# Tensor-engine schedule of the recurrence phase: score matmuls issued one step earlier, with their operand waits rearranged

A Trainium2 kernel in raw Bass, reviewed for correctness before it was run.

## The reference

~~~python
import numpy as np
import jax
import jax.numpy as jnp
def _softmax(x, axis=-1):
    return jax.nn.softmax(x, axis=axis)
def _gelu(x):
    return jax.nn.gelu(x, approximate=True)
def _silu(x):
    return jax.nn.silu(x)
def _sigmoid(x):
    return jax.nn.sigmoid(x)
def _layernorm(x, axis=-1, eps=1e-05):
    m = jnp.mean(x, axis=axis, keepdims=True)
    v = jnp.var(x, axis=axis, keepdims=True)
    return (x - m) / jnp.sqrt(v + eps)
def _scatter_add(tgt, idx, src, axis=0):
    return tgt.at[idx].add(src)
def _segment_sum(src, seg, n):
    return jax.ops.segment_sum(src, seg, n)
kernel_name = 'mk_macaron_d1_jaxref_r2_b5610b'
def setup_inputs(seed: int=0):
    np.random.seed(seed)
    _w = jnp.asarray
    def _L0_attn_setup():
        import jax, jax.numpy as jnp
        import numpy as np
        N_HIDDEN = 512
        N_HEADS = 16
        HEAD_DIM = N_HIDDEN // N_HEADS
        KERNEL = 4
        GN_EPS = 1e-05
        def _short_conv_1d(x, weight):
            F, K = weight.shape
            xp = jnp.pad(x, ((0, 0), (K - 1, 0), (0, 0)))
            shifts = jnp.stack([xp[:, i:i + x.shape[1], :] for i in range(K)], axis=-1)
            return jnp.sum(shifts * weight[None, None, :, :], axis=-1)
        key = jax.random.key(seed)
        ks = jax.random.split(key, 16)
        B, S = (4, 2048)
        H, Hd = (N_HEADS, N_HIDDEN)
        sc = 0.02
        inp = {'x': jax.random.normal(ks[0], (B, S, Hd), dtype=jnp.float32), 'Wq': jax.random.normal(ks[1], (Hd, Hd), dtype=jnp.float32) * sc, 'bq': jnp.zeros((Hd,), jnp.float32), 'Wk': jax.random.normal(ks[2], (Hd, Hd), dtype=jnp.float32) * sc, 'bk': jnp.zeros((Hd,), jnp.float32), 'Wv': jax.random.normal(ks[3], (Hd, Hd), dtype=jnp.float32) * sc, 'bv': jnp.zeros((Hd,), jnp.float32), 'q_conv': jax.random.normal(ks[4], (Hd, KERNEL), dtype=jnp.float32) * sc, 'k_conv': jax.random.normal(ks[5], (Hd, KERNEL), dtype=jnp.float32) * sc, 'v_conv': jax.random.normal(ks[6], (Hd, KERNEL), dtype=jnp.float32) * sc, 'Wa': jax.random.normal(ks[7], (Hd, H), dtype=jnp.float32) * sc, 'ba': jnp.zeros((H,), jnp.float32), 'Wb': jax.random.normal(ks[8], (Hd, H), dtype=jnp.float32) * sc, 'bb': jnp.zeros((H,), jnp.float32), 'Wg': jax.random.normal(ks[9], (Hd, Hd), dtype=jnp.float32) * sc, 'bg': jnp.zeros((Hd,), jnp.float32), 'gn_scale': jnp.ones((Hd,), jnp.float32), 'gn_bias': jnp.zeros((Hd,), jnp.float32), 'Wo': jax.random.normal(ks[10], (Hd, Hd), dtype=jnp.float32) * sc, 'bo': jnp.zeros((Hd,), jnp.float32)}
        return inp
    _L0_attn_in = _L0_attn_setup()
    def _L0_ffn_setup():
        import jax, jax.numpy as jnp
        import numpy as np
        DIM = 512
        def _reference_tuple_inner(x, W_r, W_k, W_v, mu_r, mu_k):
            B, T, C = x.shape
            x_prev = jnp.concatenate([jnp.zeros((B, 1, C), x.dtype), x[:, :-1, :]], axis=1)
            xr = mu_r * x + (1.0 - mu_r) * x_prev
            xk = mu_k * x + (1.0 - mu_k) * x_prev
            r = jax.nn.sigmoid(jnp.einsum('btc,dc->btd', xr, W_r))
            k = jnp.einsum('btc,dc->btd', xk, W_k)
            k_act = jnp.square(jax.nn.relu(k))
            out = r * jnp.einsum('btc,dc->btd', k_act, W_v)
            new_state = x[:, -1, :]
            return (out, new_state)
        key = jax.random.key(seed)
        ks = jax.random.split(key, 6)
        B, T, C = (8, 1024, DIM)
        x = jax.random.normal(ks[0], (B, T, C), dtype=jnp.float32)
        s = 1.0 / np.sqrt(C)
        W_r = jax.random.uniform(ks[1], (C, C), jnp.float32, -s, s)
        W_k = jax.random.uniform(ks[2], (C, C), jnp.float32, -s, s)
        W_v = jax.random.uniform(ks[3], (C, C), jnp.float32, -s, s)
        mu_r = jax.random.uniform(ks[4], (C,), jnp.float32)
        mu_k = jax.random.uniform(ks[5], (C,), jnp.float32)
        return {'x': x, 'W_r': W_r, 'W_k': W_k, 'W_v': W_v, 'mu_r': mu_r, 'mu_k': mu_k}
    _L0_ffn_in = _L0_ffn_setup()
    _d = {'L0_attn_x': _L0_attn_in['x'], 'L0_attn_Wq': _L0_attn_in['Wq'], 'L0_attn_bq': _L0_attn_in['bq'], 'L0_attn_Wk': _L0_attn_in['Wk'], 'L0_attn_bk': _L0_attn_in['bk'], 'L0_attn_Wv': _L0_attn_in['Wv'], 'L0_attn_bv': _L0_attn_in['bv'], 'L0_attn_q_conv': _L0_attn_in['q_conv'], 'L0_attn_k_conv': _L0_attn_in['k_conv'], 'L0_attn_v_conv': _L0_attn_in['v_conv'], 'L0_attn_Wa': _L0_attn_in['Wa'], 'L0_attn_ba': _L0_attn_in['ba'], 'L0_attn_Wb': _L0_attn_in['Wb'], 'L0_attn_bb': _L0_attn_in['bb'], 'L0_attn_Wg': _L0_attn_in['Wg'], 'L0_attn_bg': _L0_attn_in['bg'], 'L0_attn_gn_scale': _L0_attn_in['gn_scale'], 'L0_attn_gn_bias': _L0_attn_in['gn_bias'], 'L0_attn_Wo': _L0_attn_in['Wo'], 'L0_attn_bo': _L0_attn_in['bo'], 'L0_ffn_W_r': _L0_ffn_in['W_r'], 'L0_ffn_W_k': _L0_ffn_in['W_k'], 'L0_ffn_W_v': _L0_ffn_in['W_v'], 'L0_ffn_mu_r': _L0_ffn_in['mu_r'], 'L0_ffn_mu_k': _L0_ffn_in['mu_k']}
    _x0 = _d['L0_attn_x']
    _d['L0_attn_x'] = jax.random.normal(jax.random.fold_in(jax.random.key(seed), 1), (8, 1024, 512), dtype=_x0.dtype)
    del _x0
    return _d
def reference(L0_attn_x, L0_attn_Wq, L0_attn_bq, L0_attn_Wk, L0_attn_bk, L0_attn_Wv, L0_attn_bv, L0_attn_q_conv, L0_attn_k_conv, L0_attn_v_conv, L0_attn_Wa, L0_attn_ba, L0_attn_Wb, L0_attn_bb, L0_attn_Wg, L0_attn_bg, L0_attn_gn_scale, L0_attn_gn_bias, L0_attn_Wo, L0_attn_bo, L0_ffn_W_r, L0_ffn_W_k, L0_ffn_W_v, L0_ffn_mu_r, L0_ffn_mu_k):
    def _L0_attn_ref(x, Wq, bq, Wk, bk, Wv, bv, q_conv, k_conv, v_conv, Wa, ba, Wb, bb, Wg, bg, gn_scale, gn_bias, Wo, bo):
        import jax, jax.numpy as jnp
        import numpy as np
        N_HIDDEN = 512
        N_HEADS = 16
        HEAD_DIM = N_HIDDEN // N_HEADS
        KERNEL = 4
        GN_EPS = 1e-05
        def _short_conv_1d(x, weight):
            F, K = weight.shape
            xp = jnp.pad(x, ((0, 0), (K - 1, 0), (0, 0)))
            shifts = jnp.stack([xp[:, i:i + x.shape[1], :] for i in range(K)], axis=-1)
            return jnp.sum(shifts * weight[None, None, :, :], axis=-1)
        B, S, _ = x.shape
        h, d = (N_HEADS, HEAD_DIM)
        q = jax.nn.silu(_short_conv_1d(x @ Wq + bq, q_conv)).reshape(B, S, h, d)
        q = q / (jnp.linalg.norm(q, axis=-1, keepdims=True) + 1e-06)
        k = jax.nn.silu(_short_conv_1d(x @ Wk + bk, k_conv)).reshape(B, S, h, d)
        k = k / (jnp.linalg.norm(k, axis=-1, keepdims=True) + 1e-06)
        v = jax.nn.silu(_short_conv_1d(x @ Wv + bv, v_conv)).reshape(B, S, h, d)
        alpha = jax.nn.sigmoid(x @ Wa + ba)
        beta = jax.nn.sigmoid(x @ Wb + bb)
        out_gate = jax.nn.silu(x @ Wg + bg)
        qT = jnp.transpose(q, (1, 0, 2, 3))
        kT = jnp.transpose(k, (1, 0, 2, 3))
        vT = jnp.transpose(v, (1, 0, 2, 3))
        aT = jnp.transpose(alpha, (1, 0, 2))
        bT = jnp.transpose(beta, (1, 0, 2))
        def _step(Sst, inputs):
            q_t, k_t, v_t, a_t, b_t = inputs
            a = a_t[:, :, None, None]
            b = b_t[:, :, None, None]
            Sk = jnp.einsum('bhde,bhe->bhd', Sst, k_t)
            delta_gated = v_t - a_t[:, :, None] * Sk
            update = b * jnp.einsum('bhd,bhe->bhde', delta_gated, k_t)
            Sst = a * Sst + update
            o_t = jnp.einsum('bhde,bhe->bhd', Sst, q_t)
            return (Sst, o_t)
        S0 = jnp.zeros((B, h, d, d), dtype=x.dtype)
        _, outs = jax.lax.scan(_step, S0, (qT, kT, vT, aT, bT))
        outs = jnp.transpose(outs, (1, 0, 2, 3)).reshape(B, S, N_HIDDEN)
        g = outs.reshape(B, S, h, d)
        mu = jnp.mean(g, axis=(1, 3), keepdims=True)
        var = jnp.mean(jnp.square(g), axis=(1, 3), keepdims=True) - jnp.square(mu)
        g = (g - mu) * jax.lax.rsqrt(var + GN_EPS)
        y = g.reshape(B, S, N_HIDDEN) * gn_scale + gn_bias
        return out_gate * y @ Wo + bo
    def _L0_ffn_ref(x, W_r, W_k, W_v, mu_r, mu_k):
        import jax, jax.numpy as jnp
        import numpy as np
        DIM = 512
        def _reference_tuple_inner(x, W_r, W_k, W_v, mu_r, mu_k):
            B, T, C = x.shape
            x_prev = jnp.concatenate([jnp.zeros((B, 1, C), x.dtype), x[:, :-1, :]], axis=1)
            xr = mu_r * x + (1.0 - mu_r) * x_prev
            xk = mu_k * x + (1.0 - mu_k) * x_prev
            r = jax.nn.sigmoid(jnp.einsum('btc,dc->btd', xr, W_r))
            k = jnp.einsum('btc,dc->btd', xk, W_k)
            k_act = jnp.square(jax.nn.relu(k))
            out = r * jnp.einsum('btc,dc->btd', k_act, W_v)
            new_state = x[:, -1, :]
            return (out, new_state)
        return _reference_tuple_inner(x, W_r, W_k, W_v, mu_r, mu_k)[0]
    x = L0_attn_x
    x = x + 0.5 * _L0_ffn_ref(_layernorm(x, axis=-1), L0_ffn_W_r, L0_ffn_W_k, L0_ffn_W_v, L0_ffn_mu_r, L0_ffn_mu_k)
    x = x + _L0_attn_ref(_layernorm(x, axis=-1), L0_attn_Wq, L0_attn_bq, L0_attn_Wk, L0_attn_bk, L0_attn_Wv, L0_attn_bv, L0_attn_q_conv, L0_attn_k_conv, L0_attn_v_conv, L0_attn_Wa, L0_attn_ba, L0_attn_Wb, L0_attn_bb, L0_attn_Wg, L0_attn_bg, L0_attn_gn_scale, L0_attn_gn_bias, L0_attn_Wo, L0_attn_bo)
    x = x + 0.5 * _L0_ffn_ref(_layernorm(x, axis=-1), L0_ffn_W_r, L0_ffn_W_k, L0_ffn_W_v, L0_ffn_mu_r, L0_ffn_mu_k)
    return x
_drawn_inputs = setup_inputs
def setup_inputs(seed=0):
    import zlib
    import numpy as np
    out = dict(_drawn_inputs(seed))
    spreads = {'L0_attn_bq': (0.0, 0.8),
     'L0_attn_bk': (0.0, 0.8),
     'L0_attn_bv': (0.0, 0.8),
     'L0_attn_ba': (0.0, 2.0),
     'L0_attn_bb': (0.0, 0.8),
     'L0_attn_bg': (0.0, 0.8),
     'L0_attn_gn_scale': (1.0, 0.6),
     'L0_attn_gn_bias': (0.0, 0.742),
     'L0_attn_bo': (0.0, 0.1)}
    factors = {'L0_attn_Wa': 8.0, 'L0_attn_Wb': 8.0, 'L0_ffn_W_r': 3.182, 'L0_ffn_mu_r': 6.516}
    for name, (base, spread) in spreads.items():
        noise = np.random.default_rng([zlib.crc32(name.encode()), seed]).standard_normal(out[name].shape)
        drawn = base * np.exp(spread * noise) if base else spread * noise
        out[name] = jnp.asarray(drawn.astype(out[name].dtype))
    for name, factor in factors.items():
        out[name] = (out[name] * factor).astype(out[name].dtype)
    return out
~~~

## The kernel before

This version passed the check below.

Parts that the change does not touch are left out, as marked.

~~~python
from contextlib import ExitStack
import concourse.bass as bass
from concourse import mybir
F32 = mybir.dt.float32
F32R = mybir.dt.float32r
ALU = mybir.AluOpType
ACT = mybir.ActivationFunctionType
P = 128
C = 512
KT = C // P
B, S = 8, 1024
TOK = 512
NT = B * S // TOK
TPB = S // TOK
H, HD = 16, 32
HG = P // HD
CH = 32
NCH = S // CH
CPT = TOK // CH
TAPS = 4
LN_EPS = 1e-5
NQ, NK_, NV = range(3)
K_DECAY, K_BETA, K_QNORM, K_KNORM, K_QDECAY, K_KDECAY = range(6)
# ... lines 24 to 29 left out
def product(nc, out, w_hi, w_lo, m, x_hi, x_lo, width=P, tiles=range(KT)):
    terms = [(w, x) for w, x in ((w_hi, x_hi), (w_hi, x_lo), (w_lo, x_hi))]
    last = None
    for k in tiles:
        for n, (w, x) in enumerate(terms):
            last = nc.tensor.matmul(out, w[:, k, m * width:(m + 1) * width], x[:, k, :],
                                    start=(k == 0 and n == 0), stop=(k == KT - 1 and n == 2))
    return last
def build_identity(nc, pool, ident, done):
# ... lines 39 to 42 left out
def ffn_phase(nc, tag, src, dst, w_dram, mu_dram):
    with ExitStack() as ctx:
        def sb(name, shape, dt=F32):
            return ctx.enter_context(nc.sbuf_tensor(f"{tag}_{name}", shape, dt))
        def sem(name):
            return nc.alloc_semaphore(f"{tag}_{name}")
        W = {n: (sb(f"w{n}h", [P, KT, C], F32R), sb(f"w{n}l", [P, KT, C], F32R)) for n in "rkv"}
# ... lines 50 to 72 left out
        ps_mean = ctx.enter_context(nc.psum_tensor(f"{tag}_mean", [P, TOK], F32))
        ps_rstd = ctx.enter_context(nc.psum_tensor(f"{tag}_rstd", [P, TOK], F32))
        ring = [ctx.enter_context(nc.psum_tensor(f"{tag}_ring{n}", [P, TOK], F32)) for n in range(6)]
# ... lines 76 to 127 left out
        def _(dve):
            PER = 2
# ... lines 130 to 286 left out
        def _(pool):
# ... lines 288 to 292 left out
            def slot(t, more):
# ... lines 294 to 297 left out
                for m in range(KT):
                    pool.wait_ge(v_used, KT * t + m + 1)
                    added = nc.gpsimd.tensor_tensor(out[:, m, :], gate[:, m, :], xres[:, m, :], ALU.add)
                    if m == KT - 1:
                        added.then_inc(out_ready, 1)
                    elif not more:
                        added.then_inc(out_piece, 1)
            build_identity(nc, pool, ident[:], ident_step)
# ... lines 306 to 381 left out
        def _(pe):
# ... lines 383 to 412 left out
            def first_var():
                for i in range(2):
                    pe.wait_ge(squares0, i + 1)
                    for j in range(KT):
                        last = nc.tensor.matmul(ps_rstd[:, j:j + 1], half2[:, i, j * P:(j + 1) * P], mean_w[:, 0:1],
                                                start=(i == 0 and j == 0), stop=True, skip_group_check=True)
                last.then_inc(var_done, 1)
            def first_r():
# ... lines 421 to 465 left out
def attn_in_phase(nc, tag, src, streams, coeffs, last_decay, gate_dram, w_dram, wab_dram, bias_dram, ab_bias_dram, conv_dram):
    with ExitStack() as ctx:
        def sb(name, shape, dt=F32):
            return ctx.enter_context(nc.sbuf_tensor(f"{tag}_{name}", shape, dt))
        def pb(name):
            return ctx.enter_context(nc.psum_tensor(f"{tag}_ps_{name}", [P, TOK], F32))
        def sem(name):
            return nc.alloc_semaphore(f"{tag}_{name}")
        HROWS = slice(2 * H, 4 * H)
        BROWS = slice(4 * H, 6 * H)
        W = {n: (sb(f"w{n}h", [P, KT, C], F32R), sb(f"w{n}l", [P, KT, C], F32R)) for n in "qkvg"}
# ... lines 477 to 530 left out
        D_STEPS, D_UNITS, P_STEPS, P_UNITS = TAPS + 1, 8, 2 * TAPS, 4
        COEFF_DMAS = 16 * 7
# ... lines 533 to 780 left out
        def _(act):
# ... lines 782 to 787 left out
            def high(t, s):
                act.wait_ge(norm_step, t + 1)
                if not isinstance(t, int) or t > 1:
                    act.wait_ge(group_done, 16 * (t - 1))
                nc.scalar.activation(xh[s][:], xc[:], ACT.Copy).then_inc(x_high, 1)
# ... lines 793 to 823 left out
            def slot(t, s, more):
# ... lines 825 to 827 left out
                for u in range(12):
# ... lines 829 to 831 left out
                    if u == 4:
# ... lines 833 to 836 left out
                        nc.scalar.activation(beta[HROWS, :], ps_ab[BROWS, :], ACT.Sigmoid,
                                             bias=ab_bias[BROWS, :]).then_inc(beta_ready, 1)
                    if more and u == 7:
                        deviation(t + 1)
                    if more and u == 10:
                        high(t + 1, 1 - s)
                act.wait_ge(heads_summed, 8 * t + 8)
# ... lines 844 to 869 left out
        def _(pe):
# ... lines 871 to 889 left out
            def slot(t, s, more):
# ... lines 891 to 894 left out
                for u in range(16):
                    j, m = divmod(u, KT)
                    if m == 0:
                        pe.wait_ge(w_split["qkvg"[j]], 1)
                    if more and u == 1:
                        mean(t + 1)
                    if u < 4:
# ... lines 902 to 907 left out
                    if 5 <= u < 13:
                        head_sums(t, u - 5)
                    if more and u == 7:
                        var(t + 1)
                    if more and u == 11:
                        spread_rstd(t + 1)
            pe.wait_ge(ready, 1)
# ... lines 915 to 922 left out
DELTA, IN_BLOCK, OFF_BLOCK = range(3)
BLOCK = 4
PAIRS = B // 2
G = 2 * KT
def recurrence_masks():
# ... lines 928 to 930 left out
    return np.stack([np.tile(k, (1, G)) for k in kinds], axis=1).astype(np.float32)
def recurrence_phase(nc, tag, streams, coeffs, last_decay, masks_dram, o_all, parts):
    with ExitStack() as ctx:
        def sb(name, shape, dt=F32):
            return ctx.enter_context(nc.sbuf_tensor(f"{tag}_{name}", shape, dt))
        def pb(name, width):
            t = ctx.enter_context(nc.psum_tensor(f"{tag}_ps_{name}", [P, G * width * CH], F32))
            return t[:].rearrange("p (g w i) -> p g w i", g=G, i=CH)
        def sem(name):
            return nc.alloc_semaphore(f"{tag}_{name}")
# ... lines 941 to 962 left out
        z_t, z, u = sb("z_t", tile), sb("z", tile), sb("u", tile)
        ps_scores, ps_a, ps_tg, ps_f, ps_f2 = pb("scores", 2), pb("a", 2), pb("tg", 2), pb("f", 2), pb("f2", 2)
        ps_end = pb("end", 2)
        ps_chain = pb("chain", 4)
        stat_done = sem("stat_done")
        masks_loaded, state_zero, pe_turns, sp_turns = sem("masks_loaded"), sem("state_zero"), sem("pe_turns"), sem("sp_turns")
        early_loaded, late_loaded = [sem("early0"), sem("early1")], [sem("late0"), sem("late1")]
        qk_loaded, end_loaded = sem("qk"), sem("end_loaded")
        kb_ready, dmat_ready, dnorm_ready = sem("kb"), sem("dmat"), sem("dnorm")
        dpair_ready, kbt_ready, gqk_ready, kw_ready = sem("dpair"), sem("kbt"), sem("gqk"), sem("kw")
        scores_done, apair_ready, aint_ready, pt_ready, t2_ready = (
            sem("scores_done"), sem("apair"), sem("aint"), sem("pt"), sem("t2"))
        a_squared, a2t_ready, g_ready = sem("a_squared"), sem("a2t"), sem("g")
# ... lines 976 to 980 left out
        read_done, zt_ready, z_ready = sem("read_done"), sem("zt"), sem("zr")
        solved, u_ready, wrote, o_ready, state_ready = sem("solved"), sem("ur"), sem("wrote"), sem("o"), sem("state_new")
        STEPS = NCH * PAIRS
        EARLY_LOADS, LATE_LOADS = 16 * (HG + 1), 16 * (HG + 1)
# ... lines 985 to 1000 left out
        def load_qk(eng, p, c):
            eng.dma_start(qk_pe[:].rearrange("p b s g i -> p b (s g i)"),
                          chunk_rows(p, c)[:, :, 0:2 * KT * CH]).then_inc(qk_loaded, 16)
        block = ctx.enter_context(nc.Block())
        @block.sync
        def _(sp):
# ... lines 1007 to 1020 left out
            def slot(p, c):
                n = c * PAIRS + p
                more = (lambda ahead: not isinstance(n, int) or n + ahead < STEPS)
                if more(3):
                    sp.wait_ge(scores_done, n + 3)
# ... lines 1026 to 1042 left out
        def _(pool):
            mul = ALU.mult
            def scale(m, s, loads):
                pool.wait_ge(early_loaded[s], EARLY_LOADS * loads)
                if not isinstance(m, int) or m > 0:
                    pool.wait_ge(scores_done, m)
                    pool.wait_ge(kbt_ready, m)
                nc.gpsimd.tensor_tensor(kb[:], k_in[s][:].rearrange("p b g i -> p (b g) i"),
                                        early[s][:, K_BETA].rearrange("p b g i -> p (b g) i"), mul).then_inc(kb_ready, 1)
            def scale_more(m, s, s4):
                pool.wait_ge(dmat_ready, m + 1)
                if not isinstance(m, int) or m > 0:
                    pool.wait_ge(pt_ready, m)
                nc.gpsimd.tensor_tensor(d_norm[:], dmat[:].unsqueeze(1).to_broadcast(pair),
                                        early[s][:, K_QNORM:K_KNORM + 1].rearrange("p k b g i -> p k (b g) i"),
                                        mul).then_inc(dnorm_ready, 1)
                pool.wait_ge(dnorm_ready, m + 1)
                if not isinstance(m, int) or m > 0:
                    pool.wait_ge(apair_ready, m)
                nc.gpsimd.tensor_tensor(d_pair[:], d_norm[:, 1].unsqueeze(1).to_broadcast(pair),
                                        masks[:, IN_BLOCK:OFF_BLOCK + 1, :].rearrange("p w (g i) -> p w g i", i=CH),
                                        mul).then_inc(dpair_ready, 1)
                pool.wait_ge(kbt_ready, m + 1)
                if not isinstance(m, int) or m > 3:
                    pool.wait_ge(kwp_ready, m - 3)
                nc.gpsimd.tensor_tensor(kwp_next[s4][:, 0], kb_t[:], dmat[:, :, CH - 1:CH].to_broadcast(tile), mul).then_inc(kw_ready, 1)
            def first_inverse(m):
                pool.wait_ge(apair_ready, m + 1)
                if not isinstance(m, int) or m > 0:
                    pool.wait_ge(tf_ready, m)
                nc.gpsimd.tensor_tensor(tg[:, 0], masks[:, DELTA, :].rearrange("p (g i) -> p g i", i=CH), a_pair[:, 0],
# ... lines 1074 to 1079 left out
            def decay_qk(m, s, loads):
                pool.wait_ge(late_loaded[s], LATE_LOADS * loads)
                if not isinstance(m, int) or m > 0:
                    pool.wait_ge(read_done, m)
                nc.gpsimd.tensor_tensor(gqk[:].rearrange("p w (b g) i -> p w b (g i)", b=2),
# ... lines 1085 to 1099 left out
            def slot(p, c):
                n = c * PAIRS + p
                more = (lambda ahead: not isinstance(n, int) or n + ahead < STEPS)
                if more(3):
                    scale(n + 3, (p + 1) % 2, c * 2 + (p + 3) // 2 + 1)
# ... lines 1105 to 1117 left out
        def _(dve):
            tr = nc.vector.transpose
            def scans(m, s, loads):
                dve.wait_ge(early_loaded[s], EARLY_LOADS * loads)
                if not isinstance(m, int) or m > 0:
                    dve.wait_ge(kw_ready, m)
                    dve.wait_ge(dnorm_ready, m)
# ... lines 1125 to 1128 left out
            def triangles(m, s):
                dve.wait_ge(scores_done, m + 1)
                dve.wait_ge(dpair_ready, m + 1)
                if not isinstance(m, int) or m > 0:
                    dve.wait_ge(a_squared, m)
                    dve.wait_ge(g_ready, m)
# ... lines 1135 to 1139 left out
                dve.wait_ge(kw_ready, m + 1)
                nc.vector.tensor_tensor(kwp_next[s][:, 1], ps_scores[:, :, 0, :], d_norm[:, 0], ALU.mult).then_inc(pt_ready, 1)
            def inverse(n):
                dve.wait_ge(f4_done, n + 1)
# ... lines 1144 to 1156 left out
            def after_a(m):
                dve.wait_ge(a_squared, m + 1)
                if not isinstance(m, int) or m > 0:
                    dve.wait_ge(tg_done, m)
                    dve.wait_ge(tf_ready, m)
                tr(a2_t[:], ps_a[:, :, 0, :]).then_inc(a2t_ready, 1)
                nc.vector.tensor_tensor(tg[:, 1], a_pair[:, 1], ps_a[:, :, 1, :], ALU.subtract).then_inc(g_ready, 1)
            def after_f(m):
                dve.wait_ge(f_squared, m + 1)
                if not isinstance(m, int) or m > 0:
                    dve.wait_ge(f2_squared, m)
                    dve.wait_ge(y2_ready, m)
                nc.vector.tensor_tensor(yf[:, 0], tf[:, 0], ps_f[:, :, 0, :], ALU.subtract).then_inc(y1_ready, 1)
                tr(f2_t[:], ps_f[:, :, 1, :]).then_inc(f2t_ready, 1)
            def after_tg(m):
                dve.wait_ge(tg_done, m + 1)
                dve.wait_ge(t2_ready, m + 1)
                dve.wait_ge(g_ready, m + 1)
                if not isinstance(m, int) or m > 0:
                    dve.wait_ge(f_squared, m)
                    dve.wait_ge(y1_ready, m)
                nc.vector.tensor_tensor(tf[:], tg[:], both(ps_tg), ALU.add).then_inc(tf_ready, 1)
                dve.wait_ge(tf_ready, m + 1)
                tr(f_t[:], tf[:, 1]).then_inc(ft_ready, 1)
            def after_f2(m):
                dve.wait_ge(f2_squared, m + 1)
                if not isinstance(m, int) or m > 0:
                    dve.wait_ge(f4_done, m)
                tr(f4_t[:], ps_f2[:, :, 1, :]).then_inc(f4t_ready, 1)
                dve.wait_ge(y1_ready, m + 1)
                if not isinstance(m, int) or m > 0:
                    dve.wait_ge(inv_ready, m)
                nc.vector.tensor_tensor(y2[:], yf[:, 0], ps_f2[:, :, 0, :], ALU.add).then_inc(y2_ready, 1)
            def turn_state(n, p):
                if not isinstance(n, int) or n > 1:
                    dve.wait_ge(state_ready, n - 1)
                    dve.wait_ge(read_done, n)
                tr(state_t[:], state_of(p)).then_inc(state_t_ready, 1)
            def new_state(n, p):
                dve.wait_ge(o_ready, n + 1)
                dve.wait_ge(sdec_ready, n + 1)
                nc.vector.tensor_tensor(state_of(p), s_decayed[:], ps_chain[:, :, 0, :], ALU.add).then_inc(state_ready, 1)
            nc.vector.memset(state[:], 0.0).then_inc(state_zero, 1)
            dve.wait_ge(masks_loaded, 16)
            dve.wait_ge(state_zero, 1)
            def first_stats(b, gs):
                dve.wait_ge(o_ready, STEPS - PAIRS + b // 2 + 1)
                for g in gs:
                    for half in range(TPB):
                        last = nc.vector.bn_stats(parts[:, g, half, :], o_all[:, b, g, half * TOK:(half + 1) * TOK])
                last.then_inc(stat_done, 1)
            scans(0, 0, 1)
            triangles(0, 0)
            scans(1, 1, 1)
            after_a(0)
            triangles(1, 1)
            after_tg(0)
            after_a(1)
            scans(2, 0, 2)
            after_f(0)
            after_tg(1)
            after_f2(0)
            turn_state(0, 0)
            def slot(p, c):
                n = c * PAIRS + p
                more = (lambda ahead: not isinstance(n, int) or n + ahead < STEPS)
                if more(2):
                    triangles(n + 2, (p + 2) % PAIRS)
                inverse(n)
                residual(n, p, c * 2 + p // 2 + 1)
                if more(2):
                    after_a(n + 2)
                else:
                    first_stats(0, range(2) if more(1) else range(2, KT))
                if more(1):
                    after_f(n + 1)
                if more(3):
                    scans(n + 3, (p + 1) % 2, c * 2 + (p + 3) // 2 + 1)
                if more(2):
                    after_tg(n + 2)
                if more(1):
                    after_f2(n + 1)
                    turn_state(n + 1, (p + 1) % PAIRS)
                    new_state(n, p)
            with dve.Fori(0, NCH - 1) as c:
                for p in range(PAIRS):
                    slot(p, c)
            for p in range(PAIRS):
                slot(p, NCH - 1)
        @block.scalar
        def _(act):
            def f_square(m):
                act.wait_ge(f2t_ready, m + 1)
                if not isinstance(m, int) or m > 0:
                    act.wait_ge(f2_squared, m)
                nc.scalar.activation(yf[:, 1], ps_f[:, :, 1, :], ACT.Copy).then_inc(f2_ready, 1)
            def update(n):
                act.wait_ge(solved, n + 1)
                act.wait_ge(wrote, n)
                nc.scalar.activation(u[:], ps_end[:, :, 1, :], ACT.Copy).then_inc(u_ready, 1)
            def output(n, p, c):
                act.wait_ge(wrote, n + 1)
                nc.scalar.activation(o_all[:, 2 * p:2 * p + 2, :, bass.ds(c * CH, CH)],
                                     ps_chain[:, :, 1, :].rearrange("p (b g) i -> p b g i", b=2), ACT.Copy).then_inc(o_ready, 1)
            def write_terms(m, s):
                if not isinstance(m, int) or m > 0:
                    act.wait_ge(wrote, m)
                act.wait_ge(kw_ready, m + 1)
                act.wait_ge(pt_ready, m + 1)
                nc.scalar.activation(kwp[:], kwp_next[s][:], ACT.Copy).then_inc(kwp_ready, 1)
            load_qk(act, 0, 0)
            act.dma_start(masks[:], masks_dram).then_inc(masks_loaded, 16)
            load_late(act, 0, 0, 0)
            for h in range(HG):
                act.dma_start(end_decay[h * HD:(h + 1) * HD].rearrange("p g b c -> p (g b c)"),
                              last_decay[h].rearrange("g n -> (g n)").unsqueeze(0).to_broadcast([HD, B * NCH * KT])).then_inc(end_loaded, 16)
            load_late(act, 1, 0, 1)
            write_terms(0, 0)
            f_square(0)
            def slot(p, c):
                n = c * PAIRS + p
                more = not isinstance(n, int) or n + 1 < STEPS
                if more:
                    f_square(n + 1)
                update(n)
                output(n, p, c)
                if more:
                    write_terms(n + 1, (p + 1) % PAIRS)
            with act.Fori(0, NCH - 1) as c:
                for p in range(PAIRS):
                    slot(p, c)
            for p in range(PAIRS):
                slot(p, NCH - 1)
        @block.tensor
        def _(pe):
            def per_head(out, lhs_t, rhs, done, firsts=(0,)):
                pe.sem_inc(pe_turns, 1)
                for g in range(G):
                    for h in range(HG):
                        rows = slice(h * HD, (h + 1) * HD)
                        last = nc.tensor.matmul(out(rows, g), lhs_t(rows, g), rhs(rows, g), start=g in firsts,
                                                stop=True, skip_group_check=True)
                last.then_inc(done, 1)
            def scores_operands(m):
                pe.wait_ge(qk_loaded, 16 * (m + 1))
                pe.wait_ge(kb_ready, m + 1)
            def scores(m):
                per_head(lambda r, g: ps_scores[r, g, :, :], lambda r, g: kb[r, g, :],
                         lambda r, g: qk_pe[r, g // KT, :, g % KT, :], scores_done)
            def a_square(m):
                pe.wait_ge(aint_ready, m + 1)
                per_head(lambda r, g: ps_a[r, g, :, :], lambda r, g: a_in_t[r, g, :], lambda r, g: a_pair[r, :, g, :], a_squared)
            def blocks(m):
                pe.wait_ge(t2_ready, m + 1)
                pe.wait_ge(g_ready, m + 1)
                per_head(lambda r, g: ps_tg[r, g, :, :], lambda r, g: a2_t[r, g, :], lambda r, g: tg[r, :, g, :], tg_done)
            def f_square(m):
                pe.wait_ge(ft_ready, m + 1)
                if not isinstance(m, int) or m > 0:
                    pe.wait_ge(f2_ready, m)
                per_head(lambda r, g: ps_f[r, g, :, :], lambda r, g: f_t[r, g, :], lambda r, g: tf[r, :, g, :], f_squared)
            def f_fourth(m):
                pe.wait_ge(f2_ready, m + 1)
                per_head(lambda r, g: ps_f2[r, g, :, :], lambda r, g: f2_t[r, g, :], lambda r, g: yf[r, :, g, :], f2_squared)
            def inverse(n):
                pe.wait_ge(y2_ready, n + 1)
                pe.wait_ge(u_ready, n)
                per_head(lambda r, g: ps_end[r, g, 0, :], lambda r, g: f4_t[r, g, :], lambda r, g: y2[r, g, :], f4_done)
            def from_state(n):
                pe.wait_ge(gqk_ready, n + 1)
                if isinstance(n, int) and n == 0:
                    pe.wait_ge(state_t_ready, 1)
                pe.wait_ge(state_ready, n)
                per_head(lambda r, g: ps_chain[r, g, 1:3, :], lambda r, g: state_t[r, g, :], lambda r, g: gqk[r, :, g, :],
                         read_done, firsts=(0, KT))
            def solve(n):
                pe.wait_ge(z_ready, n + 1)
                per_head(lambda r, g: ps_end[r, g, 1, :], lambda r, g: inv_t[r, g, :], lambda r, g: z[r, g, :], solved)
            def into_state(n):
                pe.wait_ge(u_ready, n + 1)
                per_head(lambda r, g: ps_chain[r, g, 0:2, :], lambda r, g: u[r, g, :], lambda r, g: kwp[r, :, g, :], wrote,
                         firsts=())
            scores_operands(0)
            scores(0)
            a_square(0)
            scores_operands(1)
            pe.wait_ge(pt_ready, 1)
            scores(1)
            blocks(0)
            a_square(1)
            f_square(0)
            blocks(1)
            f_fourth(0)
            pe.wait_ge(state_t_ready, 1)
            scores_operands(2)
            def slot(n):
                more = (lambda ahead: not isinstance(n, int) or n + ahead < STEPS)
                if more(2):
                    scores(n + 2)
                inverse(n)
                from_state(n)
                if more(2):
                    a_square(n + 2)
                if more(1):
                    f_square(n + 1)
                solve(n)
                if more(2):
                    blocks(n + 2)
                if more(1):
                    f_fourth(n + 1)
                if more(3):
                    scores_operands(n + 3)
                into_state(n)
            with pe.Fori(0, STEPS - 3) as n:
                slot(n)
            slot(STEPS - 3)
            slot(STEPS - 2)
            slot(STEPS - 1)
def attn_out_phase(nc, tag, o_all, parts, gate_dram, src, dst, wo_dram, vec_dram):
    with ExitStack() as ctx:
        def sb(name, shape, dt=F32):
            return ctx.enter_context(nc.sbuf_tensor(f"{tag}_{name}", shape, dt))
        def sem(name):
            return nc.alloc_semaphore(f"{tag}_{name}")
        RING = 7
        XS = 6
        w_hi, w_lo = sb("w_hi", [P, KT, C], F32R), sb("w_lo", [P, KT, C], F32R)
        gate = [sb(f"gate{s}", [P, KT, TOK]) for s in range(2)]
        high = [sb(f"high{s}", [P, KT, TOK], F32R) for s in range(2)]
        low = [sb(f"low{s}", [P, KT, TOK], F32R) for s in range(2)]
        x = sb("x", [P, XS, TOK])
        vec = sb("vec", [P, 3, KT])
        head_mean = sb("head_mean", [P, P])
        moments = sb("moments", [P, KT, 2])
        head = sb("head", [P, KT, 2])
        m2, var, std, rstd, mu_scale = (sb(n, [P, KT]) for n in ("m2", "var", "std", "rstd", "mu_scale"))
        scale, shift = sb("scale", [P, B, KT]), sb("shift", [P, B, KT])
        ps_head = ctx.enter_context(nc.psum_tensor(f"{tag}_ps_head", [P, TOK], F32))
        ring = [ctx.enter_context(nc.psum_tensor(f"{tag}_ring{n}", [P, TOK], F32)) for n in range(RING)]
        w_loaded, w_split, ready, pool_step = sem("w_loaded"), sem("w_split"), sem("ready"), sem("pool_step")
        gate_loaded = [sem("gate_loaded0"), sem("gate_loaded1")]
        vec_loaded = sem("vec_loaded")
        gate0_loaded = [sem(f"gate0_loaded{j}") for j in range(2)]
        x_loaded, stored = [sem(f"x_loaded{s}") for s in range(XS)], [sem(f"stored{s}") for s in range(XS)]
        stat_step, partial_done, head_summed, rooted, scaled = (
            sem("stat_step"), sem("partial_done"), sem("head_summed"), sem("rooted"), sem("scaled"))
        normed, gated, high_ready, low_ready = sem("normed"), sem("gated"), sem("high_ready"), sem("low_ready")
        projected, added = sem("projected"), sem("added")
        def o_tile(t):
            return o_all[:, t // TPB, :, t % TPB * TOK:(t % TPB + 1) * TOK]
        block = ctx.enter_context(nc.Block())
        @block.sync
        def _(sp):
            def load_gate(t):
                sp.dma_start(gate[t % 2][:], gate_dram[t, :, :, :]).then_inc(gate_loaded[t % 2], 16)
            def load_x(n):
                sp.dma_start(x[:, n % XS, :], src[n // KT, :, n % KT, :]).then_inc(x_loaded[n % XS], 16)
            sp.dma_start(vec[:], vec_dram).then_inc(vec_loaded, 16)
            sp.dma_start(x[:, 0:KT, :], wo_dram).then_inc(w_loaded, 16)
            for j in range(2):
                sp.dma_start(gate[0][:, 2 * j:2 * j + 2, :], gate_dram[0, :, 2 * j:2 * j + 2, :]).then_inc(gate0_loaded[j], 16)
            load_gate(1)
            for n in range(KT, XS):
                load_x(n)
            sp.wait_ge(w_split, 2)
            for n in range(KT):
                load_x(n)
            sp.wait_ge(gated, KT)
            load_gate(2)
            for n in range(KT * NT):
                if n % KT == 0 and n // KT + 3 < NT:
                    sp.wait_ge(gated, n + 2 * KT)
                    load_gate(n // KT + 3)
                sp.wait_ge(added, n + 1)
                sp.dma_start(dst[n // KT, :, n % KT, :], x[:, n % XS, :]).then_inc(stored[n % XS], 16)
                if 0 < n and n - 1 + XS < KT * NT:
                    sp.wait_ge(stored[(n - 1) % XS], 16 * ((n - 1) // XS + 1))
                    load_x(n - 1 + XS)
            for s in range(XS):
                sp.wait_ge(stored[s], 16 * len(range(s, KT * NT, XS)))
        @block.vector
        def _(dve):
            STEPS = 11
            def partial(b, g):
                for half in range(TPB):
                    last = nc.vector.bn_stats(parts[:, g, half, :], o_all[:, b, g, half * TOK:(half + 1) * TOK])
                last.then_inc(stat_step if g == KT - 1 else partial_done, 1)
            def aggregate(b):
                if b > 0:
                    dve.wait_ge(partial_done, (KT - 1) * b)
                    dve.wait_ge(stat_step, STEPS * b + 1)
                    dve.wait_ge(head_summed, b)
                for g in range(KT):
                    last = nc.vector.bn_aggr(moments[:, g, :], parts[:, g, :, :].rearrange("p a s -> p (a s)"))
                last.then_inc(stat_step, 1)
                dve.wait_ge(stat_step, STEPS * b + 2)
                nc.vector.tensor_tensor(m2[:], moments[:, :, 0], moments[:, :, 0], ALU.mult).then_inc(stat_step, 1)
                dve.wait_ge(stat_step, STEPS * b + 3)
                nc.vector.tensor_tensor(moments[:, :, 1], moments[:, :, 1], m2[:], ALU.add).then_inc(stat_step, 1)
            def head_variance(b):
                dve.wait_ge(head_summed, b + 1)
                nc.vector.tensor_copy(head[:].rearrange("p g s -> p (g s)"), ps_head[:, 0:2 * KT]).then_inc(stat_step, 1)
                dve.wait_ge(stat_step, STEPS * b + 5)
                nc.vector.tensor_tensor(m2[:], head[:, :, 0], head[:, :, 0], ALU.mult).then_inc(stat_step, 1)
                dve.wait_ge(stat_step, STEPS * b + 6)
                nc.vector.tensor_tensor(var[:], head[:, :, 1], m2[:], ALU.subtract).then_inc(stat_step, 1)
                dve.wait_ge(stat_step, STEPS * b + 7)
                nc.vector.tensor_scalar_add(var[:], var[:], 1e-5).then_inc(stat_step, 1)
            def head_scale(b):
                dve.wait_ge(rooted, b + 1)
                nc.vector.reciprocal(rstd[:], std[:]).then_inc(stat_step, 1)
                dve.wait_ge(stat_step, STEPS * b + 9)
                nc.vector.tensor_tensor(scale[:, b, :], rstd[:], vec[:, 0, :], ALU.mult).then_inc(stat_step, 1)
                dve.wait_ge(stat_step, STEPS * b + 10)
                nc.vector.tensor_tensor(mu_scale[:], head[:, :, 0], scale[:, b, :], ALU.mult).then_inc(stat_step, 1)
                dve.wait_ge(stat_step, STEPS * b + 11)
                nc.vector.tensor_tensor(shift[:, b, :], vec[:, 1, :], mu_scale[:], ALU.subtract).then_inc(scaled, 1)
            def split_low(t, g):
                dve.wait_ge(high_ready, KT * t + g + 1)
                if t > 1:
                    dve.wait_ge(projected, KT * (t - 1))
                nc.vector.tensor_tensor(low[t % 2][:, g, :], o_tile(t)[:, g, :], high[t % 2][:, g, :].bitcast(F32),
                                        ALU.subtract).then_inc(low_ready, 1)
            def finish(t, m):
                n = KT * t + m
                dve.wait_ge(x_loaded[n % XS], 16 * (n // XS + 1))
                dve.wait_ge(projected, n + 1)
                nc.vector.scalar_tensor_tensor(out=x[:, n % XS, :], in0=ring[n % RING][:], scalar=vec[:, 2, m:m + 1],
                                               in1=x[:, n % XS, :], op0=ALU.add, op1=ALU.add).then_inc(added, 1)
            dve.sem_inc(stat_step, 1)
            aggregate(0)
            head_variance(0)
            dve.wait_ge(vec_loaded, 16)
            head_scale(0)
            for g in range(KT):
                partial(1, g)
            aggregate(1)
            dve.wait_ge(w_loaded, 16)
            nc.vector.tensor_copy(w_hi[:], x[:, 0:KT, :]).then_inc(w_split, 1)
            dve.wait_ge(w_split, 1)
            nc.vector.tensor_tensor(w_lo[:], x[:, 0:KT, :], w_hi[:].bitcast(F32), ALU.subtract).then_inc(w_split, 1)
            for g in range(KT):
                split_low(0, g)
            head_variance(1)
            head_scale(1)
            for t in range(NT):
                b, s = divmod(t, TPB)
                for m in range(KT):
                    if t + 1 < NT:
                        split_low(t + 1, m)
                    if t == 0:
                        partial(2, m)
                    elif m < 2 and b + 3 - (s == 0) < B:
                        partial(b + 3 - (s == 0), m + 2 * (s == 0))
                    if b + 2 < B and s == 0 and m == (KT - 1 if t == 0 else 1):
                        aggregate(b + 2)
                    if b + 2 < B and s == 1 and m == 2:
                        head_variance(b + 2)
                    if b + 2 < B and s == 1 and m == 3:
                        head_scale(b + 2)
                    finish(t, m)
        @block.gpsimd
        def _(pool):
# ... lines 1520 to 1527 left out
            for t in range(NT):
                if t > 0:
                    pool.wait_ge(gate_loaded[t % 2], 16 * ((t + 1) // 2))
                for g in range(KT):
                    if t == 0 and g % 2 == 0:
                        pool.wait_ge(gate0_loaded[g // 2], 16)
                    pool.wait_ge(normed, KT * t + g + 1)
# ... lines 1535 to 1537 left out
        def _(act):
# ... lines 1539 to 1558 left out
            for t in range(NT):
                b, s = divmod(t, TPB)
                for g in range(KT):
                    if t + 2 < NT:
                        norm(t + 2, g)
                    if t + 1 < NT:
                        split(t + 1, g)
                if s == 1 and b + 2 < B:
                    root(b + 2)
        @block.tensor
        def _(pe):
# ... lines 1570 to 1590 left out
            for t in range(1, NT):
                b, s = divmod(t, TPB)
                pe.wait_ge(low_ready, KT * t + KT)
                for m in range(KT):
                    project(t, m)
                    if s == 1 and m == 0 and b + 2 < B:
                        head_stats(b + 2)
def macaron_block(nc, x, masks, ffn_w, ffn_mu, attn_w, wab, attn_bias, ab_bias, taps, wo, out_vec, out):
    x1 = nc.dram_tensor("x1", [NT, P, KT, TOK], F32).ap()
    x2 = nc.dram_tensor("x2", [NT, P, KT, TOK], F32).ap()
    gate = nc.dram_tensor("gate", [NT, P, KT, TOK], F32).ap()
    streams = nc.dram_tensor("streams", [B * NCH, P, 3 * KT * CH], F32).ap()
    coeffs = nc.dram_tensor("coeffs", [PAIRS, NCH, 6, 2, H, CH], F32).ap()
    last_decay = nc.dram_tensor("last_decay", [HG, KT, B * NCH], F32).ap()
# ... lines 1605 to 1608 left out
    with nc.sbuf_tensor("o_all", [P, B, KT, S], F32) as o_all, nc.sbuf_tensor("parts", [P, KT, TPB, 6], F32) as parts:
# ... lines 1610 to 1615 left out
def kernel(**inputs):
# ... lines 1617 to 1643 left out
    d = {name: nc.dram_tensor(name, v.shape, mybir.dt.from_np(v.dtype), kind="ExternalInput").ap() for name, v in arrays.items()}
    out = nc.dram_tensor("out", [NT, P, KT, TOK], F32, kind="ExternalOutput").ap()
# ... lines 1646 to 1652 left out
~~~

## The change

The change issues the score matmuls three steps ahead, between `solve(n)` and `blocks(n + 2)`, instead of two steps ahead at the top of the slot. The scores then fill time in which the tensor engine would wait on the solve chain, and the next slot can start with `inverse(n)` at once. The wait for the q/k load moves into `f_fourth`, one slot before the scores that need it, and the `kb_ready` wait moves into `scores`. The `u_ready` wait in `inverse` is dropped because `into_state` of the previous step has already made it.

~~~diff
--- before.py
+++ after.py
@@ -1296,12 +1296,12 @@
                         rows = slice(h * HD, (h + 1) * HD)
                         last = nc.tensor.matmul(out(rows, g), lhs_t(rows, g), rhs(rows, g), start=g in firsts,
                                                 stop=True, skip_group_check=True)
                 last.then_inc(done, 1)
-            def scores_operands(m):
-                pe.wait_ge(qk_loaded, 16 * (m + 1))
+            def scores(m):
                 pe.wait_ge(kb_ready, m + 1)
-            def scores(m):
+                if isinstance(m, int) and m < 4:
+                    pe.wait_ge(qk_loaded, 16 * (m + 1))
                 per_head(lambda r, g: ps_scores[r, g, :, :], lambda r, g: kb[r, g, :],
                          lambda r, g: qk_pe[r, g // KT, :, g % KT, :], scores_done)
             def a_square(m):
                 pe.wait_ge(aint_ready, m + 1)
@@ -1316,12 +1316,13 @@
                     pe.wait_ge(f2_ready, m)
                 per_head(lambda r, g: ps_f[r, g, :, :], lambda r, g: f_t[r, g, :], lambda r, g: tf[r, :, g, :], f_squared)
             def f_fourth(m):
                 pe.wait_ge(f2_ready, m + 1)
+                if not isinstance(m, int) or m + 3 < STEPS:
+                    pe.wait_ge(qk_loaded, 16 * (m + 4))
                 per_head(lambda r, g: ps_f2[r, g, :, :], lambda r, g: f2_t[r, g, :], lambda r, g: yf[r, :, g, :], f2_squared)
             def inverse(n):
                 pe.wait_ge(y2_ready, n + 1)
-                pe.wait_ge(u_ready, n)
                 per_head(lambda r, g: ps_end[r, g, 0, :], lambda r, g: f4_t[r, g, :], lambda r, g: y2[r, g, :], f4_done)
             def from_state(n):
                 pe.wait_ge(gqk_ready, n + 1)
                 if isinstance(n, int) and n == 0:
@@ -1335,44 +1336,40 @@
             def into_state(n):
                 pe.wait_ge(u_ready, n + 1)
                 per_head(lambda r, g: ps_chain[r, g, 0:2, :], lambda r, g: u[r, g, :], lambda r, g: kwp[r, :, g, :], wrote,
                          firsts=())
-            scores_operands(0)
             scores(0)
             a_square(0)
-            scores_operands(1)
             pe.wait_ge(pt_ready, 1)
             scores(1)
             blocks(0)
             a_square(1)
             f_square(0)
+            pe.wait_ge(pt_ready, 2)
+            scores(2)
             blocks(1)
             f_fourth(0)
             pe.wait_ge(state_t_ready, 1)
-            scores_operands(2)
             def slot(n):
                 more = (lambda ahead: not isinstance(n, int) or n + ahead < STEPS)
-                if more(2):
-                    scores(n + 2)
                 inverse(n)
                 from_state(n)
                 if more(2):
                     a_square(n + 2)
                 if more(1):
                     f_square(n + 1)
                 solve(n)
+                if more(3):
+                    scores(n + 3)
                 if more(2):
                     blocks(n + 2)
                 if more(1):
                     f_fourth(n + 1)
-                if more(3):
-                    scores_operands(n + 3)
                 into_state(n)
             with pe.Fori(0, STEPS - 3) as n:
                 slot(n)
-            slot(STEPS - 3)
-            slot(STEPS - 2)
-            slot(STEPS - 1)
+            for n in range(STEPS - 3, STEPS):
+                slot(n)
 def attn_out_phase(nc, tag, o_all, parts, gate_dram, src, dst, wo_dram, vec_dram):
     with ExitStack() as ctx:
         def sb(name, shape, dt=F32):
             return ctx.enter_context(nc.sbuf_tensor(f"{tag}_{name}", shape, dt))
~~~

## The check

The check is the build for the chip, then a run in the instruction-level simulator with its race detector on. The run must end, and the outputs must be finite and agree with the reference within bounds. The ways it can end:

A. it passes
B. a data race: two accesses to the same memory (SBUF, PSUM or DRAM) that nothing orders, a PSUM bank conflict among them
C. a semaphore race: a wait that different increments can meet, or an increment or clear that is not ordered with a wait and can change what the wait sees
D. deadlock or hang: instructions wait on each other for ever, whether the build finds the cycle, the simulator stops, or the run times out
E. NaN or inf turns up in an output or on the way
F. wrong values: finite, but they differ from the reference by more than the check allows
G. a read of memory that was never written or still holds another tile's data, or an access out of bounds
H. the build refuses the kernel: no space, an operand or instruction that the hardware rules do not allow, or a check of the builder such as low-precision accumulation
I. the chip stops the program with an error

## The review, before the run

The change touches only the tensor-engine stream of `recurrence_phase`. `STEPS` = 32 × 4 = 128.

**ps_scores reuse.** `scores(n + 3)` overwrites the bank that DVE `triangles(n + 2)` reads. PE's explicit `pt_ready` waits exist only in the prologue. In a slot, `solve(n)` waits `z_ready` n+1. DVE runs `triangles(n + 2)`, `inverse(n)`, `residual(n)` in that order, so the reads are over. In the prologue, `pe.wait_ge(pt_ready, 2)` covers `scores(2)`. Safe, assuming the hidden `residual` raises `z_ready`.

**kb.** There is one buffer. `scores` waits `kb_ready` m+1, and the pool's `scale(m)` waits `scores_done` m and `kbt_ready` m. To reuse `kb`, `scale(n + 3)` needs only `scores(n + 2)` and `scans(n + 2)`, both from slot n-1. No cycle here.

**ps_end without the `u_ready` wait.** ACT `update(n)` reads column block 1 and `inverse(n + 1)` writes block 0 of the same bank. `into_state(n)` waits `u_ready` n+1 earlier in PE order, so the deleted wait was redundant. DVE's read of block 0 precedes `z_ready`, which `solve` waits for.

**Other PSUM banks.**
- ps_a: `blocks(n + 1)` waited `g_ready` n+2 before `a_square(n + 2)`.
- ps_tg: `f_square(n + 1)` waits `ft_ready` n+2 before `blocks(n + 2)`.
- ps_f2: `inverse(n)` waits `y2_ready` n+1 before `f_fourth(n + 1)`.
- ps_chain: the order of `from_state` and `into_state` is unchanged.

**qk_pe ordering.** SP reloads the single buffer after `sp.wait_ge(scores_done, n + 3)`. `scores` with a symbolic index no longer waits on `qk_loaded`. It relies on the previous slot's `f_fourth`, whose `16 * (m + 4)` means load m+3 has landed. `f_fourth(0)` waits 64, which covers `scores(3)`. `scores(n + 3)` precedes `f_fourth(n + 1)`, so load n+4 can be released in time. No data race on the operand.

**qk_loaded counts at the end of the loop.** This is the place that deserves the least trust. The guard is `if not isinstance(m, int) or m + 3 < STEPS`. Inside `pe.Fori(0, STEPS - 3)` the index is a loop variable, so the wait is always emitted.

The loop runs n = 0..124. On its last trip, n = 124, the slot calls `f_fourth(125)`, which waits for `qk_loaded` ≥ 16 × 129 = 2064. That asks for load number 128, counted from 0.

The loads are 0..127. `load_qk` adds 16 each time, and SP's slot is guarded by `more(3)`, so its last load is 127, at n = 124. The semaphore ends at 16 × 128 = 2048, and nothing visible adds more.

The old code waited for `scores_operands(n + 3)` in the same trip, which is 16 × 128 = 2048 at n = 124. The loop bound suited a look-ahead of three, while the new wait looks four ahead of n. The integer guard would skip this wait for m = 125, but m = 125 is reached only through the symbolic loop. The unrolled tail starts at `slot(125)`, which calls `f_fourth(126)`.

With PE stopped there, `f2_squared` never reaches 126, so DVE stops in `after_f2(125)`. `into_state(124)` is not issued, so `wrote` stays at 124 and ACT stops in `output(124)`. No other engine can supply the missing load.

**Possible earlier failures.** `f_fourth(n + 1)` now also needs SP to have finished slot n. The hidden SP lines should wait on consumers of the early and late buffers, which run before that point. If one waited on `into_state(n)`, the result would be the same class of failure, only sooner. `scores_done` now runs ahead of `blocks` and `into_state`, but the visible waits on it guard only kb, qk_pe and ps_scores.

**Shapes, dtypes, numerics.** The matmuls, operands and start flags are unchanged.

Chances: A 5%, B 4%, C 2%, D 86%, E 0.5%, F 1%, G 0.5%, H 0.5%, I 0.5%.

Forecast: D

## The result

The version deadlocked.

~~~text
DeadlockException: Deadlock detected!
simulate(): machine quiescent with 6 timeline(s) still parked — deadlock:
  core 0 I-5029: parked on SemWait { wait: SyncWait { sync_type: semaphore, id: 142, ant_name: Some("rec_zt"), wait_mode: sem_ge_imm, wait_value: Some(126), wait_reg: None }, receive_overhead_ns: 0 }
  core 0 I-5246: parked on SemWait { wait: SyncWait { sync_type: semaphore, id: 119, ant_name: Some("rec_apair"), wait_mode: sem_ge_imm, wait_value: Some(128), wait_reg: None }, receive_overhead_ns: 8 }
  core 0 I-5643: parked on SemWait { wait: SyncWait { sync_type: semaphore, id: 133, ant_name: Some("rec_f2_squared"), wait_mode: sem_ge_imm, wait_value: Some(126), wait_reg: None }, receive_overhead_ns: 11 }
  core 0 I-5875: parked on SemWait { wait: SyncWait { sync_type: semaphore, id: 146, ant_name: Some("rec_wrote"), wait_mode: sem_ge_imm, wait_value: Some(125), wait_reg: None }, receive_overhead_ns: 8 }
  core 0 I-5878: parked on DeviceAcquire { device: Engine { engine: Activation, component: WAIT_STAGE }, role: OTHER, parts: DeviceParts { mask: 65535, mode: 0 } }
  core 0 I-6486: parked on SemWait { wait: SyncWait { sync_type: semaphore, id: 109, ant_name: Some("rec_qk"), wait_mode: sem_ge_reg, wait_value: None, wait_reg: Some("PE_tmp_6483") }, receive_overhead_ns: 12 }
  The program has branches, so an instruction said to be still to come may never run.
  Core 0: PE is stuck at I-6486 (EventSemaphore, just before kernel.py:1297): rec_qk (Sem109) is 2048 and must be >= 2064. Everything found on this core that adds to it has run; ACT I-5756 (DMACopy, kernel.py:1002) is the last in program order.
  Core 0: SP is stuck at I-5029 (EventSemaphore, just before kernel.py:998): rec_zt (Sem142) is 125 and must be >= 126. DVE I-5671 (TensorTensor, kernel.py:1151) would add 1, but comes 16 instructions after I-5643, where DVE is stuck; 2 more instructions would add to it.
  Core 0: PL is stuck at I-5246 (EventSemaphore, just before kernel.py:1073): rec_apair (Sem119) is 127 and must be >= 128. DVE I-5659 (TensorTensor, kernel.py:1136) would add 1, but comes 10 instructions after I-5643, where DVE is stuck.
  Core 0: ACT is stuck at I-5875 (Activation, kernel.py:1259): rec_wrote (Sem146) is 124 and must be >= 125. PE I-6552 (Matmult, kernel.py:1297) adds 1 on each pass of its loop, and PE is stuck in that loop at I-6486; 3 more instructions would add to it.
[cut]
~~~

## The repair

A later version passed the same check. Against the failing version:

~~~diff
--- before.py
+++ after.py
@@ -1293,51 +1293,51 @@
                 pe.sem_inc(pe_turns, 1)
                 for g in range(G):
                     for h in range(HG):
                         rows = slice(h * HD, (h + 1) * HD)
                         last = nc.tensor.matmul(out(rows, g), lhs_t(rows, g), rhs(rows, g), start=g in firsts,
                                                 stop=True, skip_group_check=True)
                 last.then_inc(done, 1)
             def scores(m):
                 pe.wait_ge(kb_ready, m + 1)
-                if isinstance(m, int) and m < 4:
+                if isinstance(m, int) and m < 3:
                     pe.wait_ge(qk_loaded, 16 * (m + 1))
                 per_head(lambda r, g: ps_scores[r, g, :, :], lambda r, g: kb[r, g, :],
                          lambda r, g: qk_pe[r, g // KT, :, g % KT, :], scores_done)
             def a_square(m):
                 pe.wait_ge(aint_ready, m + 1)
                 per_head(lambda r, g: ps_a[r, g, :, :], lambda r, g: a_in_t[r, g, :], lambda r, g: a_pair[r, :, g, :], a_squared)
             def blocks(m):
                 pe.wait_ge(t2_ready, m + 1)
                 pe.wait_ge(g_ready, m + 1)
                 per_head(lambda r, g: ps_tg[r, g, :, :], lambda r, g: a2_t[r, g, :], lambda r, g: tg[r, :, g, :], tg_done)
             def f_square(m):
                 pe.wait_ge(ft_ready, m + 1)
                 if not isinstance(m, int) or m > 0:
                     pe.wait_ge(f2_ready, m)
                 per_head(lambda r, g: ps_f[r, g, :, :], lambda r, g: f_t[r, g, :], lambda r, g: tf[r, :, g, :], f_squared)
             def f_fourth(m):
                 pe.wait_ge(f2_ready, m + 1)
-                if not isinstance(m, int) or m + 3 < STEPS:
-                    pe.wait_ge(qk_loaded, 16 * (m + 4))
                 per_head(lambda r, g: ps_f2[r, g, :, :], lambda r, g: f2_t[r, g, :], lambda r, g: yf[r, :, g, :], f2_squared)
             def inverse(n):
                 pe.wait_ge(y2_ready, n + 1)
                 per_head(lambda r, g: ps_end[r, g, 0, :], lambda r, g: f4_t[r, g, :], lambda r, g: y2[r, g, :], f4_done)
             def from_state(n):
                 pe.wait_ge(gqk_ready, n + 1)
                 if isinstance(n, int) and n == 0:
                     pe.wait_ge(state_t_ready, 1)
                 pe.wait_ge(state_ready, n)
                 per_head(lambda r, g: ps_chain[r, g, 1:3, :], lambda r, g: state_t[r, g, :], lambda r, g: gqk[r, :, g, :],
                          read_done, firsts=(0, KT))
             def solve(n):
                 pe.wait_ge(z_ready, n + 1)
+                if not isinstance(n, int) or n + 3 < STEPS:
+                    pe.wait_ge(qk_loaded, 16 * (n + 4))
                 per_head(lambda r, g: ps_end[r, g, 1, :], lambda r, g: inv_t[r, g, :], lambda r, g: z[r, g, :], solved)
             def into_state(n):
                 pe.wait_ge(u_ready, n + 1)
                 per_head(lambda r, g: ps_chain[r, g, 0:2, :], lambda r, g: u[r, g, :], lambda r, g: kwp[r, :, g, :], wrote,
                          firsts=())
             scores(0)
             a_square(0)
             pe.wait_ge(pt_ready, 1)
             scores(1)
~~~

## Which parts matter

Each of these was run through the same check:

- only the part of the repair at lines 1302 to 1302 (from `if isinstance(m, int) and m < 4:`) of the failing version: deadlocked, as before
- only the part of the repair at lines 1320 to 1321 (from `if not isinstance(m, int) or m + 3 < STEPS:`) of the failing version: failed with a data race ("RaceCondition: Single-core race (core 0) / READ(rec_qk_pe) without proper synchronization with prior op WRITE(rec_qk_pe) that updates rec_qk to 64, but this READ only waited on rec_qk >= 48 since its last clear or decrement (17 increments before that are not counted). The prior op is SDMA packets on HWDGE queue of SP (qSPDynamicHW) engines 0,1,2,3,4,5,6,7,8,9,10,11,12,13,14,15 (#286 on engine 0). / Prior Instruction I-4707 :  SP DMACopy out=[dt.float32@rec_qk_pe_set:[[512, 128], [256, 2], [1, 256]], R64[SP_bcreg0_lo:SP_bcreg0_hi]] in=[dt.float32@streams_")
- only the part of the repair at lines 1335 to 1335 (from `per_head(lambda r, g: ps_end[r, g, 1, :], lambda r, g: inv_t[r, g, :],`) of the failing version: deadlocked, as before
- the repair without its part at lines 1302 to 1302 (from `if isinstance(m, int) and m < 4:`) of the failing version: passed the check
- the repair without its part at lines 1320 to 1321 (from `if not isinstance(m, int) or m + 3 < STEPS:`) of the failing version: deadlocked, as before
- the repair without its part at lines 1335 to 1335 (from `per_head(lambda r, g: ps_end[r, g, 1, :], lambda r, g: inv_t[r, g, :],`) of the failing version: failed with a data race ("RaceCondition: Single-core race (core 0) / READ(rec_qk_pe) without proper synchronization with prior op WRITE(rec_qk_pe) that updates rec_qk to 64, but this READ only waited on rec_qk >= 48 since its last clear or decrement (17 increments before that are not counted). The prior op is SDMA packets on HWDGE queue of SP (qSPDynamicHW) engines 0,1,2,3,4,5,6,7,8,9,10,11,12,13,14,15 (#286 on engine 0). / Prior Instruction I-4707 :  SP DMACopy out=[dt.float32@rec_qk_pe_set:[[512, 128], [256, 2], [1, 256]], R64[SP_bcreg0_lo:SP_bcreg0_hi]] in=[dt.float32@streams_")

## Why

**The fault.** The lines are the wait the change adds to `f_fourth` and the guard over it:

`if not isinstance(m, int) or m + 3 < STEPS:`
`pe.wait_ge(qk_loaded, 16 * (m + 4))`

`STEPS` is 128. `with pe.Fori(0, STEPS - 3) as n:` runs n = 0..124. Each trip calls `f_fourth(n + 1)`, so the wait asks for 16 × (n + 5). Inside the loop the index is not a Python int, so the guard always emits the wait. On the last trip, n = 124, m is 125 and the target is 16 × 129 = 2064.

One q/k load per step, at 16 each, gives 128 × 16 = 2048. The report agrees: "rec_qk (Sem109) is 2048 and must be >= 2064", and everything found that adds to it has run. The wait mode is `sem_ge_reg`, which fits a value computed from the loop index. The guard would have dropped this wait for a literal 125, but 125 is reached only through the loop. The unrolled tail begins with `slot(125)`, which calls `f_fourth(126)`.

**Who waits for whom.** This is not a cycle. PE waits for a load that no engine issues, and the others stop behind PE.

- In trip n = 124, PE runs `solve(124)`, `scores(127)`, `blocks(126)`, then `f_fourth(125)`. It stops at the new wait, before that call's matmuls and before `into_state(124)`.
- DVE, in `slot` for n = 124, waits in `after_f2(125)` for `rec_f2_squared` 126. The matmuls just after PE's wait would have supplied it.
- ACT, in `output(124)`, waits for `rec_wrote` 125. It stands at 124, because `into_state(124)` comes after `f_fourth(125)` in PE's order.
- Pool waits for `rec_apair` 128 and SP for `rec_zt` 126. Both come from DVE instructions after the point where DVE stands.

**The repair.** It has three parts, and the partial runs decide between them.

- Deleting the `f_fourth` wait removes the deadlock. The repair without this part deadlocked, and each of the other two parts alone left the deadlock as it was.
- The new wait in `solve` keeps `qk_pe` safe. The repair without it, and the deletion alone, both failed with a race on `rec_qk_pe`: a write that brings `rec_qk` to 64 against a read that had waited only for 48. The prologue waits for three loads, and `scores` with a loop index has no load wait of its own. So `scores(3)` could read load 3 unordered.
- Changing `m < 4` to `m < 3` has no effect. `scores` gets an int only for 0, 1 and 2, since `more(3)` is false in the tail. The repair without this part passed.

The moved wait is a cure. `solve(n)` waits for 16 × (n + 4) before its own matmuls, and `scores(n + 3)` is the next call in the same trip. Its largest value in the loop is 16 × 128 = 2048, which is reached. In the tail, n ≥ 125, so `n + 3 < STEPS` is false and no wait is emitted.

Another repair would keep the `f_fourth` wait and end the loop one trip earlier, at `STEPS - 4`, with `slot(124)` unrolled. The guard would then see the int 125 and skip the wait (not run).

**Not settled.** The SP and DVE lines behind `rec_zt`, and the DVE line behind `rec_apair`, are left out. Their place in the chain rests on the tool's account.

## On a chip

It would hang on a chip too, since the loop asks for 2064 from a semaphore that ends at 2048 (not run). This rests on the code and on the Trainium skill, "Debugging Trainium Hangs", which lists an unsatisfiable set of semaphore waits among the usual causes of a kernel hang.

## The review in hindsight

The forecast of D was right, cause included. The deciding step was to put the largest loop index into the moved wait: "On its last trip, n = 124, the slot calls `f_fourth(125)`, which waits for `qk_loaded` ≥ 16 × 129 = 2064." It set this against a total of 2048 and saw why the guard does not help: "m = 125 is reached only through the symbolic loop."

It also named two of the knock-on stops that the report shows: DVE in `after_f2(125)`, `wrote` left at 124, and ACT in `output(124)`. It did not name the Pool and SP stops, which are consequences of the DVE stop.

Its finding "No data race on the operand" was not contradicted: the run reported no race before it stopped. The partial runs support its reason: without the `f_fourth` wait and with nothing in its place, the race on `rec_qk_pe` appears.

## What to carry to other kernels

When a wait moves into a helper that is called with a shifted index, put the loop's last index into the wait and compare it with the total number of increments. A guard such as `not isinstance(m, int) or m + 3 < STEPS` drops nothing when the index is a runtime loop variable, so the loop bound itself must fit the farthest look-ahead in the body. A wait that asks too much may still be the only one that orders a buffer: here deleting it alone turned the deadlock into a data race, and moving it into `solve`, the call before its consumer, passed.
